# A change to a kernel

A Trainium2 kernel in Tile. Each change is traced through the code before it is run; then its result is given, and at the end why.

## The inputs

From the reference program:

~~~python
kernel_name = 'mk_gnn_preln_d1_gnn_r8_fca230'
_drawn_inputs = setup_inputs
def setup_inputs(seed: int=0):
    np.random.seed(seed)
    _w = jnp.asarray
    def _rec_inputs():
        import jax
        import jax.numpy as jnp
        _gk = jax.random.key(seed)
        x = -0.000202 + 1 * jax.random.normal(jax.random.fold_in(_gk, 1), (6250, 64), jnp.float32)
        _s = jax.random.randint(jax.random.fold_in(_gk, 2), (100000,), 0, 6250, jnp.int32)
        _d = jax.random.randint(jax.random.fold_in(_gk, 3), (100000,), 0, 6250, jnp.int32)
        _loop = jnp.arange(6250, dtype=jnp.int32)
        src = jnp.concatenate([_s, _d, _loop])
        dst = jnp.concatenate([_d, _s, _loop])
        _o = jnp.argsort(dst, stable=True)
        src = src[_o]
        dst = dst[_o]
        edge_attr_64 = -5.16925e-05 + 1.00005 * jax.random.normal(jax.random.fold_in(_gk, 11), (206250, 64), jnp.float32)
        return (x, src, dst, edge_attr_64)
    x, src, dst, edge_attr_64 = _rec_inputs()
    def _L0_gnn_setup():
        import jax, jax.numpy as jnp
        import numpy as np
        N_NODES = 12500
        N_EDGES = 200000
        D = 64
        key = jax.random.key(seed)
        ks = jax.random.split(key, 7)
        x = jax.random.normal(ks[0], (N_NODES, D), dtype=jnp.float32)
        edge_index = jax.random.randint(ks[1], (2, N_EDGES), 0, N_NODES, dtype=jnp.int64)
        edge_attr = jax.random.normal(ks[2], (N_EDGES, D), dtype=jnp.float32)
        s = 1.0 / np.sqrt(D)
        W1 = jax.random.normal(ks[3], (D, D), dtype=jnp.float32) * s
        b1 = jnp.zeros((D,), dtype=jnp.float32)
        W2 = jax.random.normal(ks[4], (D, D), dtype=jnp.float32) * s
        b2 = jnp.zeros((D,), dtype=jnp.float32)
        return {'x': x, 'edge_index': edge_index, 'edge_attr': edge_attr, 'W1': W1, 'b1': b1, 'W2': W2, 'b2': b2}
    _L0_gnn_all = _L0_gnn_setup()
    _L0_gnn_in = {k: v for k, v in _L0_gnn_all.items() if k in ('W1', 'b1', 'W2', 'b2')}
    del _L0_gnn_all
    return {'x': x, 'src': src, 'dst': dst, 'edge_attr_64': edge_attr_64, 'L0_gnn_W1': _L0_gnn_in['W1'], 'L0_gnn_b1': _L0_gnn_in['b1'], 'L0_gnn_W2': _L0_gnn_in['W2'], 'L0_gnn_b2': _L0_gnn_in['b2']}
def setup_inputs(seed=0):
    import zlib
    import numpy as np
    out = dict(_drawn_inputs(seed))
    spreads = {'L0_gnn_b1': (0.0, 0.8), 'L0_gnn_b2': (0.0, 0.8)}
    factors = {}
    for name, (base, spread) in spreads.items():
        noise = np.random.default_rng([zlib.crc32(name.encode()), seed]).standard_normal(out[name].shape)
        drawn = base * np.exp(spread * noise) if base else spread * noise
        out[name] = jnp.asarray(drawn.astype(out[name].dtype))
    for name, factor in factors.items():
        out[name] = (out[name] * factor).astype(out[name].dtype)
    return out
~~~

## The kernel

This version passes the check below.

~~~python
from contextlib import ExitStack
import concourse.bass as bass
import concourse.tile as tile
from concourse import mybir
from concourse.bass import ds
from concourse.masks import make_identity
from concourse._compat import with_exitstack
F32 = mybir.dt.float32
I32 = mybir.dt.int32
AF = mybir.ActivationFunctionType
ALU = mybir.AluOpType
AX = mybir.AxisListType
DVE = mybir.EngineType.DVE
N, E, D = 6250, 206250, 64
P = 128
G = 8
GE = P * G
NG = E // GE
TE = E - NG * GE
TP, TG = 71, 6
assert TP * TG == TE
TJ = 3
TD = TJ * P - (TE - P)
C = NG * G
CT = TJ + 1
W = 64
WB = 512
R = 4
NB = N // (P * R)
TN = N - NB * P * R
XC = 3
EPS = 1e-5
LOOK = 12
LAG = 3
RV = 8
RAW = 4
READY = [min(NG, -(-E * P * R * (c + 1) // (N * GE)) + 1) for c in range(NB)]
@with_exitstack
def kernel_body(
    ctx: ExitStack,
    tc: tile.TileContext,
    x: bass.AP,
    src_main: bass.AP,
    src_tail: bass.AP,
    dst_main: bass.AP,
    dst_tail: bass.AP,
    edge_attr: bass.AP,
    w1: bass.AP,
    b1: bass.AP,
    w2: bass.AP,
    b2: bass.AP,
    out: bass.AP,
):
    nc = tc.nc
    ctx.enter_context(tc.manual_schedule())
    const = ctx.enter_context(tc.tile_pool(name="const", bufs=1))
    lnp = ctx.enter_context(tc.tile_pool(name="ln", bufs=2))
    edge = ctx.enter_context(tc.tile_pool(name="edge", bufs=LOOK))
    work = ctx.enter_context(tc.tile_pool(name="work", bufs=4))
    dram = ctx.enter_context(tc.tile_pool(name="dram", bufs=1, space=bass.MemoryType.DRAM))
    psum = ctx.enter_context(tc.tile_pool(name="psum", bufs=2, space=bass.MemoryType.PSUM))
    src_sb = const.tile([P, C + CT], I32, name="src_sb")
    dst_sb = const.tile([P, C + CT], I32, name="dst_sb")
    nc.sync.dma_start(out=src_sb[:, :RAW * G], in_=src_main[:, :RAW * G])
    x_sb = const.tile([P, NB + 1, R, D], F32, name="x_sb")
    for c in range(0, NB, XC):
        nc.sync.dma_start(
            out=x_sb[:, c:c + XC].rearrange("p b r d -> p b (r d)"),
            in_=x[c * P * R:(c + XC) * P * R, :].rearrange("(b p r) d -> p b (r d)", p=P, r=R),
        )
    nc.sync.dma_start(out=x_sb[:TN, NB, 0, :], in_=x[NB * P * R:, :])
    nc.scalar.dma_start(out=src_sb[:, RAW * G:C], in_=src_main[:, RAW * G:])
    nc.scalar.dma_start(out=dst_sb[:, :C], in_=dst_main)
    eps_sb = const.tile([P, 1], F32, name="eps_sb")
    nc.vector.memset(eps_sb, EPS)
    warm = const.tile([P, 1], F32, name="warm")
    nc.scalar.activation(warm, eps_sb, AF.Sqrt)
    for t_sb, tail in ((src_sb, src_tail), (dst_sb, dst_tail)):
        flat = tail.rearrange("p j -> (p j)")
        nc.scalar.dma_start(out=t_sb[:, C:C + TJ], in_=flat[:TJ * P].rearrange("(p j) -> p j", j=TJ))
        nc.scalar.dma_start(out=t_sb[:, C + TJ:], in_=flat[TE - P:].rearrange("(p j) -> p j", j=1))
    w1_sb = const.tile([D, D], F32, name="w1_sb")
    w2_sb = const.tile([D, D], F32, name="w2_sb")
    b1_sb = const.tile([D, 1], F32, name="b1_sb")
    b2_sb = const.tile([P, D], F32, name="b2_sb")
    nc.scalar.dma_start(out=w1_sb, in_=w1)
    nc.scalar.dma_start(out=w2_sb, in_=w2)
    nc.scalar.dma_start(out=b1_sb, in_=b1.rearrange("(d o) -> d o", o=1))
    nc.scalar.dma_start(out=b2_sb, in_=b2.rearrange("(o d) -> o d", o=1).to_broadcast([P, D]))
    ident = const.tile([P, P], F32, name="ident")
    make_identity(nc, ident)
    slots = const.tile([P, WB], F32, name="slots")
    nc.gpsimd.iota(slots, pattern=[[1, WB]], base=1, channel_multiplier=0,
                   allow_small_or_imprecise_dtypes=True)
    ones = const.tile([P, P], F32, name="ones")
    nc.vector.memset(ones, 1.0)
    h_rows = dram.tile([N, D], F32, name="h_rows")
    z = const.tile([D, N + W], F32, name="z")
    nc.vector.memset(z[:, N:], 0.0)
    def attr_load(ea, g):
        if g < NG:
            nc.sync.dma_start(out=ea.rearrange("p j d -> p (j d)"),
                              in_=edge_attr[g * GE:(g + 1) * GE, :].rearrange("(p j) d -> p (j d)", j=G))
        else:
            nc.sync.dma_start(out=ea[:, :TJ].rearrange("p j d -> p (j d)"),
                              in_=edge_attr[C * P:(C + TJ) * P, :].rearrange("(p j) d -> p (j d)", j=TJ))
            nc.sync.dma_start(out=ea[:, TJ, :], in_=edge_attr[E - P:, :])
    def gather(xg, idx, n, rows):
        for j in range(n):
            nc.gpsimd.indirect_dma_start(
                out=xg[:, j, :], out_offset=None, in_=rows[:, :],
                in_offset=bass.IndirectOffsetOnAxis(ap=idx[:, j:j + 1], axis=0))
    def load(g):
        ea = edge.tile([P, G, D], F32, name="ea")
        attr_load(ea, g)
        xg = edge.tile([P, G, D], F32, name="xg")
        gather(xg, src_sb[:, cols_of(g)], G if g < NG else CT, x if g < RAW else h_rows)
        return ea, xg
    def cols_of(g):
        return slice(g * G, g * G + (G if g < NG else CT))
    loaded = [load(g) for g in range(RAW)]
    def norm_edges(xg):
        s = lnp.tile([P, XC * R], F32, name="ln_s")
        nc.vector.tensor_reduce(s[:, :G], xg, AX.X, ALU.add)
        nc.vector.tensor_scalar_mul(s[:, :G], s[:, :G], 1.0 / D)
        nc.vector.tensor_tensor(xg, xg, s[:, :G].unsqueeze(2).to_broadcast([P, G, D]), ALU.subtract)
        sq = lnp.tile([P, XC * R, D], F32, name="ln_sq")
        nc.scalar.activation(sq[:, :G], xg, AF.Square)
        v = lnp.tile([P, XC * R], F32, name="ln_v")
        nc.vector.tensor_reduce(v[:, :G], sq[:, :G], AX.X, ALU.add)
        nc.scalar.activation(v[:, :G], v[:, :G], AF.Sqrt, bias=eps_sb, scale=1.0 / D)
        nc.vector.reciprocal(v[:, :G], v[:, :G])
        nc.vector.scalar_tensor_tensor(xg, xg, 0.0, v[:, :G].unsqueeze(2).to_broadcast([P, G, D]),
                                       op0=ALU.max, op1=ALU.mult)
    def ln_head(c):
        xv, p, n = ((x_sb[:, c:c + XC].rearrange("p b r d -> p (b r) d"), P, XC * R) if c < NB
                    else (x_sb[:TN, NB, 0:1, :], TN, 1))
        s = lnp.tile([P, XC * R], F32, name="ln_s")
        nc.vector.tensor_reduce(s[:p, :n], xv, AX.X, ALU.add)
        nc.vector.tensor_scalar_mul(s[:p, :n], s[:p, :n], 1.0 / D)
        xc = lnp.tile([P, XC * R, D], F32, name="ln_xc")
        nc.vector.tensor_tensor(xc[:p, :n], xv, s[:p, :n].unsqueeze(2).to_broadcast([p, n, D]), ALU.subtract)
        sq = lnp.tile([P, XC * R, D], F32, name="ln_sq")
        nc.scalar.activation(sq[:p, :n], xc[:p, :n], AF.Square)
        return c, xc, sq, p, n
    def ln_rows(c, xc, sq, p, n):
        v = lnp.tile([P, XC * R], F32, name="ln_v")
        nc.vector.tensor_reduce(v[:p, :n], sq[:p, :n], AX.X, ALU.add)
        nc.scalar.activation(v[:p, :n], v[:p, :n], AF.Sqrt, bias=eps_sb[:p], scale=1.0 / D)
        nc.vector.reciprocal(v[:p, :n], v[:p, :n])
        h = lnp.tile([P, XC * R, D], F32, name="ln_h", bufs=3)
        nc.vector.scalar_tensor_tensor(h[:p, :n], xc[:p, :n], 0.0,
                                       v[:p, :n].unsqueeze(2).to_broadcast([p, n, D]),
                                       op0=ALU.max, op1=ALU.mult)
        if c < NB:
            nc.sync.dma_start(
                out=h_rows[c * P * R:(c + XC) * P * R, :].rearrange("(b p r) d -> p b (r d)", p=P, r=R),
                in_=h.rearrange("p (b r) d -> p b (r d)", r=R),
            )
        else:
            nc.sync.dma_start(out=h_rows[NB * P * R:, :], in_=h[:TN, 0, :])
        return c, h
    def ln_turn(c, h):
        for b in range(XC if c < NB else 1):
            pt = psum.tile([D, R, P], F32, name="big")
            n0 = (c + b) * P * R
            if c < NB:
                for r in range(R):
                    nc.tensor.transpose(pt[:, r, :], h[:, b * R + r, :], ident)
                nc.scalar.copy(z[:, n0:n0 + P * R].rearrange("d (p r) -> d r p", r=R), pt)
            else:
                nc.tensor.transpose(pt[:, 0, :TN], h[:TN, 0, :], ident[:TN, :TN])
                nc.scalar.copy(z[:, n0:N], pt[:, 0, :TN])
    heads, rows = [], []
    for c in range(0, NB + 1, XC):
        heads.append(ln_head(c))
        if len(heads) > 1:
            rows.append(ln_rows(*heads[-2]))
        if len(rows) > 1:
            ln_turn(*rows[-2])
    rows.append(ln_rows(*heads[-1]))
    ln_turn(*rows[-2])
    ln_turn(*rows[-1])
    base = const.tile([1, NG + 1], F32, name="base")
    nc.vector.tensor_copy(base, dst_sb[0:1, 0:C + 1:G])
    pb = psum.tile([P, R * D], F32, name="out", bufs=2)
    nc.tensor.matmul(pb[:, :NG + 1], ones[0:1, :], base, start=True, stop=True)
    slot = const.tile([P, C + CT], F32, name="slot")
    nc.vector.scalar_tensor_tensor(
        slot[:, :C].rearrange("p (g j) -> p g j", j=G),
        dst_sb[:, :C].rearrange("p (g j) -> p g j", j=G), 1.0,
        pb[:, :NG].unsqueeze(2).to_broadcast([P, NG, G]), op0=ALU.add, op1=ALU.subtract)
    nc.vector.scalar_tensor_tensor(
        slot[:, C:], dst_sb[:, C:], 1.0,
        pb[:, NG:NG + 1].to_broadcast([P, CT]), op0=ALU.add, op1=ALU.subtract)
    nc.vector.memset(slot[:TD, C + TJ:], 0.0)
    def combine(xg, ea, n):
        nc.vector.tensor_tensor(xg[:, :n], xg[:, :n], ea[:, :n], ALU.add)
        msg = work.tile([P, G, D], F32, name="msg")
        nc.scalar.activation(msg[:, :n], xg[:, :n], AF.Relu)
        return msg
    left = const.tile([P, C + CT], F32, name="left")
    flag = const.tile([1, 1], I32, name="flag")
    def find_left():
        nc.vector.tensor_scalar(left, slot, 1.0, None, op0=ALU.is_lt)
        nc.vector.scalar_tensor_tensor(left, slot, float(W), left, op0=ALU.is_gt, op1=ALU.add)
        nc.vector.scalar_tensor_tensor(left, dst_sb, 1.0, left, op0=ALU.add, op1=ALU.mult)
        nc.vector.memset(left[:TD, C + TJ:], 0.0)
        most = const.tile([P, 1], F32, name="most")
        nc.vector.tensor_reduce(most, left, AX.X, ALU.max)
        pf = psum.tile([P, R * D], F32, name="out", bufs=2)
        nc.tensor.matmul(pf[0:1, 0:1], most, ones[:, 0:1], start=True, stop=True)
        done = const.tile([1, NG + 1], F32, name="done")
        for c in range(-1, NB):
            to = READY[c + 1] + 1 if c + 1 < NB else NG + 1
            fr = READY[c] + 1 if c >= 0 else 0
            if fr < to:
                nc.vector.memset(done[:, fr:to], float(P * R * (c + 1)))
        nc.vector.tensor_tensor(done, base, done, ALU.is_lt)
        late = const.tile([1, 1], F32, name="late")
        nc.vector.tensor_reduce(late, done, AX.X, ALU.max)
        nc.vector.tensor_tensor(flag, late, pf[0:1, 0:1], ALU.add)
    starts = {}
    def window_start(g):
        if g % RV == 0:
            n = min(RV, NG + 1 - g)
            _, vals = nc.values_load_multi_w_load_instructions(
                dst_sb[0:1, g * G:(g + n - 1) * G + 1:G], engines=(DVE,), min_val=0, max_val=N - 1)
            for k, v in enumerate(vals):
                starts[g + k] = v
        return starts.pop(g)
    aggs = {}
    def sum_into_z(g):
        at = window_start(g)
        nc.vector.tensor_tensor(z[:, ds(at, W)], z[:, ds(at, W)], aggs.pop(g), ALU.add)
    def window_sum(g):
        n = G if g < NG else CT
        cols = cols_of(g)
        ea, xg = loaded[g] if g < RAW else load(g)
        if g < RAW:
            norm_edges(xg)
        oh = work.tile([P, G, W], F32, name="oh")
        nc.vector.tensor_tensor(
            oh[:, :n], slot[:, cols].unsqueeze(2).to_broadcast([P, n, W]),
            slots[:, :W].unsqueeze(1).to_broadcast([P, n, W]), ALU.is_equal)
        msg = combine(xg, ea, n)
        pa = psum.tile([D, W], F32, name="agg", bufs=4)
        for j in range(n):
            nc.tensor.matmul(pa, msg[:, j, :], oh[:, j, :], start=(j == 0), stop=(j == n - 1))
        aggs[g] = pa
    def hidden(c):
        n0 = c * P * R
        p, r = (P, R) if c < NB else (TN, 1)
        p1 = psum.tile([D, P * R], F32, name="big")
        nc.tensor.matmul(p1[:, :p * r], w1_sb, z[:, n0:n0 + p * r], start=True, stop=True)
        h1 = work.tile([D, R, P], F32, name="h1")
        nc.scalar.activation(h1[:, :r, :p], p1[:, :p * r].rearrange("d (p r) -> d r p", r=r), AF.Relu, bias=b1_sb)
        return h1
    def result(c, h1):
        n0 = c * P * R
        p, r = (P, R) if c < NB else (TN, 1)
        p2 = psum.tile([P, R * D], F32, name="out", bufs=2)
        for k in range(r):
            nc.tensor.matmul(p2[:p, k * D:(k + 1) * D], h1[:, k, :p], w2_sb, start=True, stop=True)
        o = work.tile([P, R, D], F32, name="o")
        nc.vector.tensor_tensor(o[:p, :r].rearrange("p r d -> p (r d)"), p2[:p, :r * D],
                                x_sb[:p, c, :r].rearrange("p r d -> p (r d)"), ALU.add)
        nc.sync.dma_start(out=out[n0:n0 + p * r, :].rearrange("(p r) d -> p (r d)", r=r),
                          in_=o[:p, :r].rearrange("p r d -> p (r d)"))
    hid = {}
    def blocks_behind(g):
        for c in sorted(hid):
            result(c, hid.pop(c))
        for c in range(NB):
            if READY[c] == g:
                hid[c] = hidden(c)
    for g in range(NG + 1):
        window_sum(g)
        if g >= LAG:
            sum_into_z(g - LAG)
            blocks_behind(g - LAG)
        if g == 8:
            find_left()
        if g == 9:
            for c in range(NB):
                nc.vector.tensor_tensor(x_sb[:, c], x_sb[:, c],
                                        b2_sb.unsqueeze(1).to_broadcast([P, R, D]), ALU.add)
            nc.vector.tensor_tensor(x_sb[:TN, NB, 0, :], x_sb[:TN, NB, 0, :], b2_sb[:TN], ALU.add)
    for g in range(NG + 1 - LAG, NG + 1):
        sum_into_z(g)
        blocks_behind(g)
    hid[NB] = hidden(NB)
    for c in sorted(hid):
        result(c, hid.pop(c))
    def all_windows(msg, lf, n):
        for w in range(0, N, WB):
            wn = min(WB, N - w)
            lw = work.tile([P, G], F32, name="lw")
            nc.vector.tensor_scalar(lw[:, :n], lf, float(w), None, op0=ALU.subtract)
            pw = psum.tile([D, WB], F32, name="big")
            for j in range(n):
                ow = work.tile([P, WB], F32, name="ow")
                nc.vector.tensor_scalar(ow[:, :wn], slots[:, :wn], lw[:, j:j + 1], None, op0=ALU.is_equal)
                nc.tensor.matmul(pw[:, :wn], msg[:, j, :], ow[:, :wn], start=(j == 0), stop=(j == n - 1))
            nc.vector.tensor_tensor(z[:, w:w + wn], z[:, w:w + wn], pw[:, :wn], ALU.add)
    any_left = nc.values_load(flag[0:1, 0:1], min_val=0, max_val=P * N)
    with tc.If(any_left > 0):
        with tc.For_i(0, NG, 1) as i:
            idx = work.tile([P, G], I32, name="idx")
            lf = work.tile([P, G], F32, name="lf")
            nc.vector.tensor_copy(idx, src_sb[:, ds(i * G, G)])
            nc.vector.tensor_copy(lf, left[:, ds(i * G, G)])
            ea = edge.tile([P, G, D], F32, name="ea")
            nc.sync.dma_start(out=ea.rearrange("p j d -> p (j d)"),
                              in_=edge_attr[ds(i * GE, GE), :].rearrange("(p j) d -> p (j d)", j=G))
            xg = edge.tile([P, G, D], F32, name="xg")
            gather(xg, idx, G, h_rows)
            all_windows(combine(xg, ea, G), lf, G)
        ea = edge.tile([P, G, D], F32, name="ea")
        attr_load(ea, NG)
        xg = edge.tile([P, G, D], F32, name="xg")
        gather(xg, src_sb[:, C:], CT, h_rows)
        all_windows(combine(xg, ea, CT), left[:, C:], CT)
        for c in range(NB + 1):
            result(c, hidden(c))
_OUTS = [((N, D), 'float32')]
def kernel(x, src, dst, edge_attr_64, L0_gnn_W1, L0_gnn_b1, L0_gnn_W2, L0_gnn_b2):
    import numpy as _np
    import concourse.bacc as _bacc
    import concourse.tile as _tile
    from concourse import mybir as _mybir
    from concourse.bass_utils import run_bass_kernel_spmd as _run
    def groups(a):
        a = _np.asarray(a)
        main = a[:NG * GE].reshape(NG, P, G).transpose(1, 0, 2).reshape(P, NG * G)
        return main, a[NG * GE:].reshape(TP, TG)
    src_main, src_tail = groups(src)
    dst_main, dst_tail = groups(dst)
    ins = {
        "x": x, "src_main": src_main, "src_tail": src_tail, "dst_main": dst_main, "dst_tail": dst_tail,
        "edge_attr": edge_attr_64, "w1": L0_gnn_W1, "b1": L0_gnn_b1, "w2": L0_gnn_W2, "b2": L0_gnn_b2,
    }
    nc = _bacc.Bacc("TRN2", target_bir_lowering=False, num_devices=1)
    arrays, args = {}, []
    for name, a in ins.items():
        a = _np.ascontiguousarray(a)
        arrays[f"in_{name}_dram"] = a
        args.append(nc.dram_tensor(f"in_{name}_dram", a.shape, _mybir.dt.from_np(a.dtype), kind="ExternalInput").ap())
    for i, (shape, dtype) in enumerate(_OUTS):
        dt = _mybir.dt.from_np(_np.dtype(dtype))
        args.append(nc.dram_tensor(f"out_{i}_dram", shape, dt, kind="ExternalOutput").ap())
    with _tile.TileContext(nc) as tc:
        kernel_body(tc, *args)
    r = _run(nc, [arrays], core_ids=[0])
    got = tuple(r.results[0][f"out_{i}_dram"] for i in range(len(_OUTS)))
    return got[0]
~~~

## The check

Each version is built for the chip and then run in the instruction-level simulator with its race detector on. The run must end, and the outputs must be finite and agree with the reference within bounds. A version can fail by a data race, a semaphore race, a deadlock, NaN or inf, wrong values, a read of memory that it has not written, or a refusal by the build. The simulator fills memory that was never written with NaN and refuses most reads of bytes that still belong to an earlier tile. Tile gives a tile its slot at its first write; tiles of one tag take their slots in the order in which the code first writes them, while other ready work may be reordered; a deadlock over slots is found when the kernel is built.

## Change 1, to the kernel above

~~~diff
--- before.py
+++ after.py
@@ -7,6 +7,8 @@
 from concourse._compat import with_exitstack
 F32 = mybir.dt.float32
 I32 = mybir.dt.int32
+I16 = mybir.dt.int16
+BF16 = mybir.dt.bfloat16
 AF = mybir.ActivationFunctionType
 ALU = mybir.AluOpType
 AX = mybir.AxisListType
@@ -30,8 +32,12 @@
 TN = N - NB * P * R
 XC = 3
 EPS = 1e-5
-LOOK = 12
-LAG = 3
+LOOK = 8
+LAG = 1
+AB = 4
+KB = NB * R + 1
+BIAS = 4096
+CUTS = (0, 13, 25, 37, KB)
 RV = 8
 RAW = 4
 READY = [min(NG, -(-E * P * R * (c + 1) // (N * GE)) + 1) for c in range(NB)]
@@ -54,9 +60,8 @@
     nc = tc.nc
     ctx.enter_context(tc.manual_schedule())
     const = ctx.enter_context(tc.tile_pool(name="const", bufs=1))
-    lnp = ctx.enter_context(tc.tile_pool(name="ln", bufs=2))
     edge = ctx.enter_context(tc.tile_pool(name="edge", bufs=LOOK))
-    work = ctx.enter_context(tc.tile_pool(name="work", bufs=4))
+    work = ctx.enter_context(tc.tile_pool(name="work", bufs=3))
     dram = ctx.enter_context(tc.tile_pool(name="dram", bufs=1, space=bass.MemoryType.DRAM))
     psum = ctx.enter_context(tc.tile_pool(name="psum", bufs=2, space=bass.MemoryType.PSUM))
     src_sb = const.tile([P, C + CT], I32, name="src_sb")
@@ -94,6 +99,17 @@
                    allow_small_or_imprecise_dtypes=True)
     ones = const.tile([P, P], F32, name="ones")
     nc.vector.memset(ones, 1.0)
+    wslots = psum.tile([P, W], F32, name="wslots", bufs=1)
+    nc.vector.tensor_copy(wslots, slots[:, :W])
+    ident_b = const.tile([P, P], BF16, name="ident_b")
+    nc.vector.tensor_copy(ident_b, ident)
+    node = const.tile([P, KB], I32, name="node")
+    nc.gpsimd.iota(node[:, :KB - 1].rearrange("p (b r) -> p b r", r=R), pattern=[[P * R, NB], [1, R]],
+                   base=BIAS, channel_multiplier=R)
+    nc.gpsimd.iota(node[:, KB - 1:], pattern=[[0, 1]], base=BIAS + NB * P * R, channel_multiplier=1)
+    ids = const.tile([P, KB, P], I16, name="ids")
+    hp = const.tile([P, KB, 3, D], BF16, name="hp")
+    nc.vector.memset(hp[:, KB - 1], 0.0)
     h_rows = dram.tile([N, D], F32, name="h_rows")
     z = const.tile([D, N + W], F32, name="z")
     nc.vector.memset(z[:, N:], 0.0)
@@ -110,28 +126,19 @@
             nc.gpsimd.indirect_dma_start(
                 out=xg[:, j, :], out_offset=None, in_=rows[:, :],
                 in_offset=bass.IndirectOffsetOnAxis(ap=idx[:, j:j + 1], axis=0))
+    def pool_cols(g):
+        if g == NG:
+            return CT
+        return G if g < RAW else G - 2 + g % 2
     def load(g):
         ea = edge.tile([P, G, D], F32, name="ea")
         attr_load(ea, g)
         xg = edge.tile([P, G, D], F32, name="xg")
-        gather(xg, src_sb[:, cols_of(g)], G if g < NG else CT, x if g < RAW else h_rows)
+        gather(xg, src_sb[:, cols_of(g)], pool_cols(g), x if g < RAW else h_rows)
         return ea, xg
     def cols_of(g):
         return slice(g * G, g * G + (G if g < NG else CT))
     loaded = [load(g) for g in range(RAW)]
-    def norm_edges(xg):
-        s = lnp.tile([P, XC * R], F32, name="ln_s")
-        nc.vector.tensor_reduce(s[:, :G], xg, AX.X, ALU.add)
-        nc.vector.tensor_scalar_mul(s[:, :G], s[:, :G], 1.0 / D)
-        nc.vector.tensor_tensor(xg, xg, s[:, :G].unsqueeze(2).to_broadcast([P, G, D]), ALU.subtract)
-        sq = lnp.tile([P, XC * R, D], F32, name="ln_sq")
-        nc.scalar.activation(sq[:, :G], xg, AF.Square)
-        v = lnp.tile([P, XC * R], F32, name="ln_v")
-        nc.vector.tensor_reduce(v[:, :G], sq[:, :G], AX.X, ALU.add)
-        nc.scalar.activation(v[:, :G], v[:, :G], AF.Sqrt, bias=eps_sb, scale=1.0 / D)
-        nc.vector.reciprocal(v[:, :G], v[:, :G])
-        nc.vector.scalar_tensor_tensor(xg, xg, 0.0, v[:, :G].unsqueeze(2).to_broadcast([P, G, D]),
-                                       op0=ALU.max, op1=ALU.mult)
     def ln_head(c):
         xv, p, n = ((x_sb[:, c:c + XC].rearrange("p b r d -> p (b r) d"), P, XC * R) if c < NB
                     else (x_sb[:TN, NB, 0:1, :], TN, 1))
@@ -148,7 +155,7 @@
         nc.vector.tensor_reduce(v[:p, :n], sq[:p, :n], AX.X, ALU.add)
         nc.scalar.activation(v[:p, :n], v[:p, :n], AF.Sqrt, bias=eps_sb[:p], scale=1.0 / D)
         nc.vector.reciprocal(v[:p, :n], v[:p, :n])
-        h = lnp.tile([P, XC * R, D], F32, name="ln_h", bufs=3)
+        h = lnp.tile([P, XC * R, D], F32, name="ln_h", bufs=5)
         nc.vector.scalar_tensor_tensor(h[:p, :n], xc[:p, :n], 0.0,
                                        v[:p, :n].unsqueeze(2).to_broadcast([p, n, D]),
                                        op0=ALU.max, op1=ALU.mult)
@@ -160,9 +167,16 @@
         else:
             nc.sync.dma_start(out=h_rows[NB * P * R:, :], in_=h[:TN, 0, :])
         return c, h
+    def ln_parts(c, h):
+        p, k, n = (P, c * R, XC * R) if c < NB else (TN, KB - 1, 1)
+        nc.scalar.copy(hp[:p, k:k + n, 0, :], h[:p, :n])
+        rest = lnp.tile([P, XC * R, D], F32, name="ln_rest")
+        nc.vector.tensor_tensor(rest[:p, :n], h[:p, :n], hp[:p, k:k + n, 0, :], ALU.subtract)
+        nc.scalar.copy(hp[:p, k:k + n, 1, :], rest[:p, :n])
+        nc.vector.tensor_tensor(hp[:p, k:k + n, 2, :], rest[:p, :n], hp[:p, k:k + n, 1, :], ALU.subtract)
     def ln_turn(c, h):
         for b in range(XC if c < NB else 1):
-            pt = psum.tile([D, R, P], F32, name="big")
+            pt = psum.tile([D, R, P], F32, name="big", bufs=1)
             n0 = (c + b) * P * R
             if c < NB:
                 for r in range(R):
@@ -172,18 +186,24 @@
                 nc.tensor.transpose(pt[:, 0, :TN], h[:TN, 0, :], ident[:TN, :TN])
                 nc.scalar.copy(z[:, n0:N], pt[:, 0, :TN])
     heads, rows = [], []
-    for c in range(0, NB + 1, XC):
-        heads.append(ln_head(c))
-        if len(heads) > 1:
-            rows.append(ln_rows(*heads[-2]))
-        if len(rows) > 1:
-            ln_turn(*rows[-2])
-    rows.append(ln_rows(*heads[-1]))
-    ln_turn(*rows[-2])
-    ln_turn(*rows[-1])
+    with tc.tile_pool(name="ln", bufs=2) as lnp:
+        for c in range(0, NB + 1, XC):
+            heads.append(ln_head(c))
+            if len(heads) > 1:
+                rows.append(ln_rows(*heads[-2]))
+            if len(rows) > 1:
+                ln_turn(*rows[-2])
+        rows.append(ln_rows(*heads[-1]))
+        ln_turn(*rows[-2])
+        ln_turn(*rows[-1])
+        for c, h in rows:
+            ln_parts(c, h)
+    for k in range(0, KB, 7):
+        nc.scalar.copy(ids[:, k:k + 7], node[:, k:k + 7].unsqueeze(2).to_broadcast([P, 7, P]))
+    hot = ctx.enter_context(tc.tile_pool(name="hot", bufs=3))
     base = const.tile([1, NG + 1], F32, name="base")
     nc.vector.tensor_copy(base, dst_sb[0:1, 0:C + 1:G])
-    pb = psum.tile([P, R * D], F32, name="out", bufs=2)
+    pb = psum.tile([P, R * D], F32, name="big", bufs=1)
     nc.tensor.matmul(pb[:, :NG + 1], ones[0:1, :], base, start=True, stop=True)
     slot = const.tile([P, C + CT], F32, name="slot")
     nc.vector.scalar_tensor_tensor(
@@ -208,7 +228,7 @@
         nc.vector.memset(left[:TD, C + TJ:], 0.0)
         most = const.tile([P, 1], F32, name="most")
         nc.vector.tensor_reduce(most, left, AX.X, ALU.max)
-        pf = psum.tile([P, R * D], F32, name="out", bufs=2)
+        pf = psum.tile([P, R * D], F32, name="big", bufs=1)
         nc.tensor.matmul(pf[0:1, 0:1], most, ones[:, 0:1], start=True, stop=True)
         done = const.tile([1, NG + 1], F32, name="done")
         for c in range(-1, NB):
@@ -229,29 +249,83 @@
             for k, v in enumerate(vals):
                 starts[g + k] = v
         return starts.pop(g)
-    aggs = {}
+    tiles = [g * G + j for g in range(NG) for j in range(pool_cols(g), G)]
+    tile_no = {c: t for t, c in enumerate(tiles)}
+    ahead = {}
+    src16 = const.tile([P, C], I16, name="src16")
+    nc.vector.tensor_scalar_add(src16, src_sb[:, :C], float(BIAS))
+    turned = psum.tile([P, 8, P], BF16, name="turned", bufs=1)
+    def spread(t):
+        if t < len(tiles):
+            nc.tensor.transpose(turned[:, t % 8, :],
+                                src16[:, tiles[t]:tiles[t] + 1].bitcast(BF16).to_broadcast([P, P]), ident_b)
+    def pick(t):
+        oh = hot.tile([P, KB, P], BF16, name="hot")
+        at = turned[:, t % 8, :].bitcast(I16)
+        for k, to in zip(CUTS, CUTS[1:]):
+            nc.vector.tensor_tensor(oh[:, k:to], at.unsqueeze(1).to_broadcast([P, to - k, P]),
+                                    ids[:, k:to], ALU.is_equal)
+        pk = psum.tile([P, 4, D], F32, name="pick", bufs=2)
+        for k in range(KB):
+            nc.tensor.matmul(pk[:, :3], oh[:, k, :], hp[:, k], start=(k == 0), stop=(k == KB - 1))
+        return pk
+    def norm_edges(xg):
+        s = hot.tile([P, G], F32, name="raw_s")
+        nc.vector.tensor_reduce(s, xg, AX.X, ALU.add)
+        nc.vector.tensor_scalar_mul(s, s, 1.0 / D)
+        nc.vector.tensor_tensor(xg, xg, s.unsqueeze(2).to_broadcast([P, G, D]), ALU.subtract)
+        sq = work.tile([P, G, D], F32, name="msg")
+        nc.scalar.activation(sq, xg, AF.Square)
+        v = hot.tile([P, G], F32, name="raw_v")
+        nc.vector.tensor_reduce(v, sq, AX.X, ALU.add)
+        nc.scalar.activation(v, v, AF.Sqrt, bias=eps_sb, scale=1.0 / D)
+        nc.vector.reciprocal(v, v)
+        nc.vector.scalar_tensor_tensor(xg, xg, 0.0, v.unsqueeze(2).to_broadcast([P, G, D]),
+                                       op0=ALU.max, op1=ALU.mult)
+    aggs, hots, taken, picks, banks = {}, {}, {}, {}, []
     def sum_into_z(g):
         at = window_start(g)
         nc.vector.tensor_tensor(z[:, ds(at, W)], z[:, ds(at, W)], aggs.pop(g), ALU.add)
+    def one_hot(g):
+        n = G if g < NG else CT
+        oh = work.tile([P, G, W], F32, name="oh")
+        nc.vector.tensor_tensor(
+            oh[:, :n], slot[:, cols_of(g)].unsqueeze(2).to_broadcast([P, n, W]),
+            wslots.unsqueeze(1).to_broadcast([P, n, W]), ALU.is_equal)
+        hots[g] = oh
+    def take(g):
+        n = pool_cols(g)
+        ea, xg = loaded[g] if g < RAW else load(g)
+        full = psum.tile([P, G, D], F32, name="full", bufs=2)
+        nc.scalar.copy(full[:, :n], ea[:, :n])
+        taken[g] = full, xg, ea
+    def pick_group(g):
+        for j in range(pool_cols(g), G if g < NG else 0):
+            t = tile_no[g * G + j]
+            spread(t + 4)
+            picks[g, j] = pick(t)
+            nc.scalar.copy(picks[g, j][:, 3], taken[g][2][:, j])
     def window_sum(g):
-        n = G if g < NG else CT
-        cols = cols_of(g)
-        ea, xg = loaded[g] if g < RAW else load(g)
+        n, m = (G, pool_cols(g)) if g < NG else (CT, CT)
+        full, xg, _ = taken.pop(g)
         if g < RAW:
             norm_edges(xg)
-        oh = work.tile([P, G, W], F32, name="oh")
-        nc.vector.tensor_tensor(
-            oh[:, :n], slot[:, cols].unsqueeze(2).to_broadcast([P, n, W]),
-            slots[:, :W].unsqueeze(1).to_broadcast([P, n, W]), ALU.is_equal)
-        msg = combine(xg, ea, n)
-        pa = psum.tile([D, W], F32, name="agg", bufs=4)
+        nc.vector.tensor_tensor(full[:, :m], full[:, :m], xg[:, :m], ALU.add)
+        for j in range(m, n):
+            nc.vector.tensor_reduce(full[:, j], picks.pop((g, j)).rearrange("p t d -> p d t"), AX.X, ALU.add)
+        msg = work.tile([P, G, D], F32, name="msg")
+        nc.scalar.activation(msg[:, :n], full[:, :n], AF.Relu)
+        oh = hots.pop(g)
+        if g % AB == 0:
+            banks.append(psum.tile([D, AB, W], F32, name="agg", bufs=1))
+        pa = banks[-1][:, g % AB]
         for j in range(n):
             nc.tensor.matmul(pa, msg[:, j, :], oh[:, j, :], start=(j == 0), stop=(j == n - 1))
         aggs[g] = pa
     def hidden(c):
         n0 = c * P * R
         p, r = (P, R) if c < NB else (TN, 1)
-        p1 = psum.tile([D, P * R], F32, name="big")
+        p1 = psum.tile([D, P * R], F32, name="big", bufs=1)
         nc.tensor.matmul(p1[:, :p * r], w1_sb, z[:, n0:n0 + p * r], start=True, stop=True)
         h1 = work.tile([D, R, P], F32, name="h1")
         nc.scalar.activation(h1[:, :r, :p], p1[:, :p * r].rearrange("d (p r) -> d r p", r=r), AF.Relu, bias=b1_sb)
@@ -259,9 +333,13 @@
     def result(c, h1):
         n0 = c * P * R
         p, r = (P, R) if c < NB else (TN, 1)
-        p2 = psum.tile([P, R * D], F32, name="out", bufs=2)
+        p2 = psum.tile([P, R * D], F32, name="big", bufs=1)
         for k in range(r):
             nc.tensor.matmul(p2[:p, k * D:(k + 1) * D], h1[:, k, :p], w2_sb, start=True, stop=True)
+        return p2
+    def store(c, p2):
+        n0 = c * P * R
+        p, r = (P, R) if c < NB else (TN, 1)
         o = work.tile([P, R, D], F32, name="o")
         nc.vector.tensor_tensor(o[:p, :r].rearrange("p r d -> p (r d)"), p2[:p, :r * D],
                                 x_sb[:p, c, :r].rearrange("p r d -> p (r d)"), ALU.add)
@@ -270,15 +348,23 @@
     hid = {}
     def blocks_behind(g):
         for c in sorted(hid):
-            result(c, hid.pop(c))
+            store(c, result(c, hid.pop(c)))
         for c in range(NB):
             if READY[c] == g:
                 hid[c] = hidden(c)
+    for t in range(4):
+        spread(t)
+    take(0)
+    one_hot(0)
     for g in range(NG + 1):
-        window_sum(g)
         if g >= LAG:
             sum_into_z(g - LAG)
             blocks_behind(g - LAG)
+        window_sum(g)
+        if g + 1 <= NG:
+            take(g + 1)
+            pick_group(g + 1)
+            one_hot(g + 1)
         if g == 8:
             find_left()
         if g == 9:
@@ -291,13 +377,13 @@
         blocks_behind(g)
     hid[NB] = hidden(NB)
     for c in sorted(hid):
-        result(c, hid.pop(c))
+        store(c, result(c, hid.pop(c)))
     def all_windows(msg, lf, n):
         for w in range(0, N, WB):
             wn = min(WB, N - w)
             lw = work.tile([P, G], F32, name="lw")
             nc.vector.tensor_scalar(lw[:, :n], lf, float(w), None, op0=ALU.subtract)
-            pw = psum.tile([D, WB], F32, name="big")
+            pw = psum.tile([D, WB], F32, name="big", bufs=1)
             for j in range(n):
                 ow = work.tile([P, WB], F32, name="ow")
                 nc.vector.tensor_scalar(ow[:, :wn], slots[:, :wn], lw[:, j:j + 1], None, op0=ALU.is_equal)
@@ -322,7 +408,7 @@
         gather(xg, src_sb[:, C:], CT, h_rows)
         all_windows(combine(xg, ea, CT), left[:, C:], CT)
         for c in range(NB + 1):
-            result(c, hidden(c))
+            store(c, result(c, hidden(c)))
 _OUTS = [((N, D), 'float32')]
 def kernel(x, src, dst, edge_attr_64, L0_gnn_W1, L0_gnn_b1, L0_gnn_W2, L0_gnn_b2):
     import numpy as _np
~~~

### Trace

1. Hunks in order.
- Constants: LOOK 12→8, LAG 3→1, new AB, KB=12*4+1=49, BIAS=4096 and CUTS.
- `lnp` leaves the outer stack; `work` goes to 3 bufs.
- New: `wslots` (PSUM), `ident_b`, `node`, `ids`, `hp`.
- `pool_cols` shortens the gathers. `norm_edges` moves to tags `raw_s`, `raw_v`, `msg`.
- `ln_h` has 5 bufs; `ln_parts` fills `hp`. The `ln` pool closes and `hot` opens.
- Tag `out` merges into `big` with bufs=1.
- New: `src16`, `turned`, `spread`, `pick`, `take`, `pick_group`, `one_hot`. `agg` becomes four slices of one bank.
- `result` splits into `result` and `store`; the main loop is reordered.

2. Does PSUM fit? `wslots` takes 1 bank. `turned` is 8*128*2=2048 B, 1 bank. `big` is 1. `pick` is 1024 B padded to a bank, times 2. `full` is 8*64*4=2048 B, times 2. `agg` is 1024 B, 1 bank. The sum is 1+1+1+2+2+1=8, exactly the eight banks. No `out` tile survives: `pb`, `pf`, `p2` all carry `name="big", bufs=1`.

3. SBUF bytes per partition. Const: four 1612-column tiles 25792, `x_sb` 13312, weights 768, `ident`/`slots`/`ones`/`ident_b` 3328, `node` 196, `ids` 12544, `hp` 18816, `z` 25256, `base` and `done` 1616, `src16` 3216; about 105000 with small tiles. Edge: 8*4096=32768. Work: 9312*3=27936. Hot: 3*12544 plus small, about 37824. That gives about 203500 against about 212800, more than 5 KiB spare. `ln` is about 34 KB (h 15360, xc, sq and rest 6144 each) and ends before `hot` begins, so the two are alternatives. If both were resident the total would overflow, but `with tc.tile_pool(name="ln", bufs=2) as lnp:` closes before `hot` is entered.

4. Does `ln` run with its slots? Heads are c=0,3,6,9,12. Head 2 needs a third `ln_xc`, and `ln_rows` of head 0 was issued after head 1, so that slot is released earlier in code order. Five `h` tiles stay live until `ln_parts`; `bufs=5` matches. `lnp` is a variable of the enclosing function, bound when the helpers are called. No `h` is used after the pool closes.

5. Are node numbers and `hp` rows aligned? `node[p, b*4+r] = 4096 + 512b + 4p + r`, matching the x layout `(b p r)`. Rows c=9 fill k=36..47. The last fills k=48 on partitions 0..105, with node 4096+6144+p. Partitions 106..127 of k=48 are zero through `nc.vector.memset(hp[:, KB - 1], 0.0)`, so no 0*NaN reaches a matmul. `ids` is filled for k=0,7,...,42, seven columns each, all 49. The largest value, 10367, fits int16.

6. Does the integer survive the bf16 transpose? `src16` holds 4096..10345, the bit patterns 0x1000 to 0x2869: positive normal bf16 numbers, neither subnormal nor NaN. With 1.0 on the identity diagonal they pass unchanged. Output `turned` is bf16 as the input is; the PSUM page of the Trainium skill says that 2-byte transposes write whole-word pairs and land correctly at unit step and even runs on 4-byte boundaries. Each slice is 128 elements at a multiple of 256 B, so that holds. The column is broadcast, so every partition i receives src of edge p at position p.

7. Ring of `turned`. Preload: t=0..3. At pick t, `spread(t + 4)` writes slot (t+4)%8, last read by pick t-4. t=0 reads slot 0 while slot 4 is written; t=4 reads slot 4, written at t=0; t=100 reads slot 4 and writes slot 0. The list has 99 even groups times 2 plus 98 odd ones, 296; t=295 is written at t=291, and `if t < len(tiles)` stops later writes. PE writes while DVE reads one bank would collide on silicon. They touch one tile, and same-bank pairs of different engines inside a tensor are serialised by Tile.

8. `pick` matmuls: `oh[:, k, :]` [128 nodes, 128 edges] and `hp[:, k]` [128,3,64] give [128 edges,192], 768 B inside one bank. Start is at k=0 only; no other group opens in that bank meanwhile. The three bf16 parts restore h to roughly fp32, and the one-hot is exact. `nc.scalar.copy(picks[g, j][:, 3], ...)` fills the fourth slice after the matmuls, before the reduction over four. So every reduced element has been written, and the reduction adds `ea` once.

9. Operand legality. `one_hot` takes `slot` from SBUF and `wslots` from PSUM. `full + xg` has one PSUM input. `pick` has `turned` in PSUM and `ids` in SBUF. The reduction has a single input. None exceeds one PSUM tensor input on VectorE. ScalarE and VectorE PSUM writes are fp32; only TensorE writes bf16 there. GpSimd's new iotas write SBUF.

10. Is any partly loaded column read? Even g≥4 gathers 6 columns, odd 7, g=201 gathers 4. `take` copies `ea[:, :n]` with the same count. In `window_sum`, columns below m use xg, and m..n-1 come from `tensor_reduce(full[:, j], ...)`. g=4: m=6, picks 6 and 7. g=5: m=7, pick 7. g=201: n=m=4, no picks. Raw groups have m=8. Relu reads `full[:, :n]`, fully written.

11. Slots over the loop. Iteration 3 runs `window_sum(3)`, then `take(4)`, two picks and `one_hot(4)`. Iteration 4 consumes both picks before group 5 creates one. At most two picks live, so bufs=2 suffices. `full` of g+2 is first written after the Relu of g. `xg` number 8 is written in iteration 7, long after `xg` 0 was used. In raw groups `sq` and the message share `msg` with three slots, each released before it is wanted. Each first write follows the release of its slot in code order, so no slot cycle forms.

12. `agg` with one buffer: at g=4 a new tile is created, but `sum_into_z(3)` is placed before `window_sum(4)`. Within a bank, start=True of group g clears bits only, not the data of g-1; that group had ended and its sum was already read. The last one, 201, is summed after the loop by `range(NG + 1 - LAG, NG + 1)`, namely g=201. `hidden(c)` still follows `sum_into_z(READY[c])`, so z is complete there.

13. `big` with one buffer: p1 is read by Relu into `h1` before p2 is written; p2 is read in `store` before the next p1. `pb` is read by both slot instructions, and `pf` by the flag addition, before the next `big` write. In the fallback, `pw` is read into z before the next window. Each chain closes in sequence.

14. Weighing. No fault was found. The riskiest new access is the int16 read of `turned` while PE refills the same bank; it closes by `spread(t + 4)` preceding `pick(t)` on one tracked tile with an eight-slot ring. Remaining doubt: build acceptance of the step-0 transposed operand and placement of `hot` over `ln`, whose deciding builder lines are not printed. The forecast is a pass.

Verdict before the run: it passes the check (chance of passing: 82 in 100).

### Result

The version passed the check.

## Why change 1 passed

A near version deadlocked:

~~~text
DeadlockException: Deadlock detected!
Tile ea_1880 (needed by I-1881, InstDMACopy from kernel.py::118) is waiting for a slot of tag 'ea' (without tag= or offset=, a tile's tag is its name) of pool 'edge' (bufs=8); all of that tag's slots are held by ea_1013, ea_1111, ea_1265, ea_1389, ea_1555, ea_1726, ea_762, ea_860.
Tile agg_753 (needed by I-754, InstMatmult from kernel.py::323) is waiting for a slot of tag 'agg' (without tag= or offset=, a tile's tag is its name) of pool 'psum' (bufs=1); all of that tag's slots are held by agg_447.
[cut]
~~~

From that version to this one (the hunks that bear on the fault; 6 others are left out):

~~~diff
--- before.py
+++ after.py
@@ -34,5 +34,5 @@
 EPS = 1e-5
 LOOK = 8
-LAG = 2
+LAG = 1
 AB = 4
 KB = NB * R + 1
@@ -358,4 +358,7 @@
     one_hot(0)
     for g in range(NG + 1):
+        if g >= LAG:
+            sum_into_z(g - LAG)
+            blocks_behind(g - LAG)
         window_sum(g)
         if g + 1 <= NG:
@@ -363,7 +366,4 @@
             pick_group(g + 1)
             one_hot(g + 1)
-        if g >= LAG:
-            sum_into_z(g - LAG)
-            blocks_behind(g - LAG)
         if g == 8:
             find_left()
~~~

The easiest break is the accumulator: tag `agg` has `bufs=1`, and one tile serves four groups (`AB = 4`). At g=4 `window_sum` appends a second tile, whose first matmul needs the slot of groups 0 to 3. That slot frees only once the sums of all four groups have read it. Here `sum_into_z(g - LAG)` with `LAG = 1` stands before `window_sum(g)`, so the sum of group 3 is issued before the first matmul of group 4.

The near version had `LAG = 2` and the sums after `pick_group`. At g=4 the matmul came ahead of the sum of group 2, and the sum of group 3 came only in iteration 5, behind a `window_sum(5)` whose reduction needs picks made on the same TensorE queue. The message says so: `agg_753`, needed by InstMatmult I-754, waits for the one slot held by `agg_447`. The eight full `ea` slots are likely its backlog. Neither edit was run alone: in code order `LAG = 1` placed after `window_sum` still puts group 3's sum behind the first matmul of group 4, and `LAG = 2` placed before it leaves that sum to g=5, but whether either version would deadlock is not shown. The rule comes from the message and the slot statement under "The check": a tile waits at its first write for a slot that is still held.

The trace in hindsight. The forecast was right. Step 12 decided it: "`sum_into_z(3)` is placed before `window_sum(4)`" is the order the near version lacked. Steps 11 and 13 closed the tags `pick`, `full`, `xg`, `msg` and `big`. Step 14 rested on builder lines that are not printed, for the transposed broadcast operand and for `hot` over the closed `ln` pool; the pass settles both for the build and the simulator, not for the chip. The trace named no second fault.

To carry over. When several groups come to share one accumulator tile with `bufs=1`, check at the first group of the next tile that the last reader of the old tile is issued before the next tile's first write; both the lag and the call's place in the loop decide it.
